# A change to a kernel

A Trainium2 kernel in raw Bass. Each change is traced through the code before it is run; then its result is given, and at the end why.

## The inputs

From the reference program:

~~~python
kernel_name = 'mk_dlrm_tower_d1_rec_r8_09a21f'
~~~

The reference program's inputs, by name, type and shape:

~~~text
dense_ctx: float32 [1024, 16]
ids: int32 [1024, 32]
tbl_0: float32 [1000, 64]
tbl_1: float32 [1000, 64]
tbl_2: float32 [12500, 64]
tbl_3: float32 [1250, 64]
tbl_4: float32 [125000, 64]
tbl_5: float32 [125000, 64]
tbl_6: float32 [1000, 64]
tbl_7: float32 [1250, 64]
tbl_8: float32 [125000, 64]
tbl_9: float32 [1000, 64]
tbl_10: float32 [12500, 64]
tbl_11: float32 [12500, 64]
tbl_12: float32 [1000, 64]
tbl_13: float32 [1250, 64]
tbl_14: float32 [1250, 64]
tbl_15: float32 [1250, 64]
tbl_16: float32 [12500, 64]
tbl_17: float32 [12500, 64]
tbl_18: float32 [1250, 64]
tbl_19: float32 [1000, 64]
tbl_20: float32 [1250, 64]
tbl_21: float32 [12500, 64]
tbl_22: float32 [12500, 64]
tbl_23: float32 [1000, 64]
tbl_24: float32 [1250, 64]
tbl_25: float32 [1250, 64]
tbl_26: float32 [12500, 64]
tbl_27: float32 [1000, 64]
tbl_28: float32 [1000, 64]
tbl_29: float32 [1000, 64]
tbl_30: float32 [1000, 64]
tbl_31: float32 [1000, 64]
W_top1: float32 [512, 512]
b_top1: float32 [512]
W_top2: float32 [512, 256]
b_top2: float32 [256]
W_top3: float32 [256, 1]
L0_rec_W: float32 [496, 64, 64]
~~~

## The kernel

This version passes the check below. Parts that the changes do not touch are left out, as marked.

~~~python
from contextlib import ExitStack
import numpy as np
import concourse.bass as bass
from concourse import mybir
ALU = mybir.AluOpType
ACT = mybir.ActivationFunctionType
AX = mybir.AxisListType
F32 = mybir.dt.float32
P = 128
B = 1024
F = 32
D = 64
FP = F // 2
BANK = 512
QB = 256
QUARTERS = B // QB
QT = QB // P
TILES = B // P
NPAIR = F * (F - 1) // 2
NCTX = 16
CHUNKS = 4
SUMS = 64
H1, H2 = 512, 256
MLP_SUMS = H1 // P + H2 // P + 1
# ... lines 25 to 39 stand in the diff
    return first_pair(i) + j - i - 1
def w_base(m):
    return sum(F - 2 * a for a in range(m))
W_COLUMNS = w_base(FP)
def row_chunks(m):
    return [] if m > 10 else {3: [12, 8], 2: [12, 7], 1: [12, 8], 0: [12, 7]}.get(m, [12])
# ... lines 46 to 63 stand in the diff
                else:
                    columns.append(("columns", q, (single, (m, ks[-1]))))
# ... lines 66 to 84 stand in the diff
                    m = x[2] + 2 * g + 1 - r
                    index[z_row(2 * a + g // 2) + r, g % 2] = pair(2 * m, 2 * m + 1)
            continue
        for half, (m, k) in enumerate(x[2]):
            for odd in (0, 1):
                for j in (0, 1):
                    index[z_row(2 * a + odd) + j, half] = pair(2 * m + odd, 2 * k + j)
    of = np.zeros(2 * P, np.int32)
    for n, (m, c) in enumerate(ROW_UNITS):
        for odd in (0, 1):
            for j in range(8):
                of[16 * n + 8 * odd + j] = pair(2 * m + odd, 2 * c + j)
# ... lines 97 to 175 stand in the diff
    with ctx:
        def sb(name, shape, dt=F32):
            return ctx.enter_context(nc.sbuf_tensor(name, shape, dt))
        def sem(name):
            return ctx.enter_context(nc.semaphore(name))
        ids_sb = sb("ids_sb", [P, TILES, F], mybir.dt.int32)
        w1_index_sb = sb("w1_index_sb", [P, CHUNKS], mybir.dt.int32)
        rows = sb("rows", [P, 2 * QT, F * D])
        w_sb = sb("w_sb", [P, W_COLUMNS, D])
        X = sb("X", [P, 2 * FP, QB])
        column_products = sb("column_products", [P, COLUMN_PRODS, 2, BANK])
        row_products = sb("row_products", [P, ROW_PRODS, 2, BANK])
        ident = sb("ident", [P, P])
        ones_window = sb("ones_window", [P, 62])
        z_nat = sb("z_nat", [P, 2 * QT, 2 * P])
        z = sb("z", [P, CHUNKS, QB])
        h1 = sb("h1", [P, H1 // P, QB])
        h2 = sb("h2", [P, H2 // P, QB])
        y = sb("y", [1, QB])
        w1_sb = sb("w1_sb", [P, CHUNKS, H1])
        w2_sb = sb("w2_sb", [P, H1 // P, H2])
        w3_sb = sb("w3_sb", [P, H2 // P])
        b1_sb = sb("b1_sb", [P, H1 // P])
        b2_sb = sb("b2_sb", [P, H2 // P])
        left = ctx.enter_context(nc.psum_tensor("left", [P, RING, 2, BANK], F32))
        turned = ctx.enter_context(nc.psum_tensor("turned", [P, BANK], F32))
        z_sum = ctx.enter_context(nc.psum_tensor("z_sum", [P, BANK], F32))
        ids_loaded = sem("ids_loaded")
        index_loaded = sem("index_loaded")
        context_loaded = [sem(f"context_loaded{b}") for b in (0, 1)]
# ... lines 206 to 212 stand in the diff
        transposed = sem("transposed")
        copied = sem("copied")
        projected = sem("projected")
        multiplied = sem("multiplied")
        dve_summed = sem("dve_summed")
        act_summed = sem("act_summed")
        summed = sem("summed")
        z_copied = sem("z_copied")
        layer_summed = sem("layer_summed")
        layer_copied = sem("layer_copied")
        y_stored = sem("y_stored")
        slot, freed = {}, []
        turn, turn_freed = {}, []
        copies = {}
        for what, n in plan:
            if what == "work":
                slot[what, n] = len(freed)
                freed.append((multiplied, n + 1))
            elif what in ("x", "zT", "wT"):
                turn[what, n] = len(turn_freed)
                copies[what, n] = len(copies) + 1
                turn_freed.append((copied, len(copies)))
            elif what == "early":
                for piece in (0, 1):
                    slot[what, piece] = len(freed)
                    freed.append((layer_copied, MLP_SUMS * n + 2 * piece + 2))
            elif what == "layer1" and n[0] < QUARTERS - 1 and n[1] % 2 == 0 or what == "layer2" and n[1] == 0 or what == "layer3":
                turn[what, n] = len(turn_freed)
                turn_freed.append((layer_copied, MLP_SUMS * n[0] + {"layer1": n[1] + 2, "layer2": 6, "layer3": 7}[what]))
        def claim(eng, n):
            if n >= RING:
                eng.wait_ge(*freed[n - RING])
            return n % RING
# ... lines 246 to 269 stand in the diff
        def least_field(x):
            return min(m for m, k in x[2]) if x[0] == "columns" else x[3] if x[0] == "rows" else x[2]
        block = ctx.enter_context(nc.Block())
        @block.sync
        def _(sp):
            sp.dma_start(ids_sb[:, :, :], ids.rearrange("(t p) f -> p t f", p=P)).then_inc(ids_loaded, 16)
            for m in range(FP - 1, -1, -1):
                for i in (2 * m, 2 * m + 1):
                    if i < F - 1:
                        a, pairs, odd = first_pair(i), F - 1 - i, i % 2
                        column = w_base(m) + 1 + odd
                        sp.dma_start(w_sb[D * odd:D * odd + D, column:column + pairs, :],
                                     W[a:a + pairs].rearrange("p d e -> d p e")).then_inc(w_loaded[m], 16)
                if m == FP // 2:
                    sp.dma_start(w1_index_sb[:, :], w1_index).then_inc(index_loaded, 16)
            context = dense_ctx.rearrange("(q t p) f -> q p t f", p=P, t=QT)
            for q in (0, 1):
                sp.dma_start(z_nat[:, QT * q:QT * (q + 1), 2 * P - NCTX:], context[q]).then_inc(context_loaded[q], 16)
            sp.dma_start(w2_sb[:, :, :], W2.rearrange("(c p) n -> p c n", p=P)).then_inc(mlp_loaded, 16)
            with nc.allow_non_contiguous_dma(reason="a few hundred words"):
                sp.dma_start(w3_sb[:, :], W3.rearrange("(c p) n -> p (c n)", p=P)).then_inc(mlp_loaded, 16)
                sp.dma_start(b1_sb[:, :], b1.rearrange("(c p) -> p c", p=P)).then_inc(mlp_loaded, 16)
                sp.dma_start(b2_sb[:, :], b2.rearrange("(c p) -> p c", p=P)).then_inc(mlp_loaded, 16)
            for q in range(QUARTERS):
                sp.wait_ge(layer_copied, MLP_SUMS * (q + 1))
                sp.dma_start(out[q * QB:(q + 1) * QB, :].rearrange("b o -> o b"), y[:, :]).then_inc(y_stored, 16)
                if q + 2 < QUARTERS:
                    sp.dma_start(z_nat[:, q % 2 * QT:(q % 2 + 1) * QT, 2 * P - NCTX:],
                                 context[q + 2]).then_inc(context_loaded[q % 2], 16)
            sp.wait_ge(y_stored, 16 * QUARTERS)
        @block.gpsimd
        def _(pool):
            nc.gpsimd.memset(ident[:, :], 0.0).then_inc(ident_zeroed, 1)
            pool.wait_ge(ident_zeroed, 1)
            nc.gpsimd.affine_select(out=ident[:, :], in_=ident[:, :], compare_op=ALU.not_equal, fill=1.0, base=0,
                                    pattern=[[-1, P]], channel_multiplier=1).then_inc(ident_ready, 1)
            pool.wait_ge(ids_loaded, 16)
            for q in range(QUARTERS):
                if q >= 2:
                    pool.wait_ge(multiplied, work_of_quarter[q - 2])
                if q == 1:
                    pool.wait_ge(index_loaded, 16)
                    for c in range(CHUNKS):
                        pool.indirect_dma_start(
# ... lines 314 to 326 stand in the diff
            dve.wait_ge(window_ready, 1)
            nc.vector.memset(ones_window[0:D, 30:31], 1.0).then_inc(window_ready, 1)
            nc.vector.memset(ones_window[D:P, 31:32], 1.0).then_inc(window_ready, 1)
            def multiply(w):
                dve.wait_ge(projected, w + 1)
                x, s = work[w], slot["work", w] % RING
                q = x[1]
                if x[0] != "rows":
                    a = columns_before[w]
                    to, of = column_products[:, a % COLUMN_PRODS, :, :], left[:, s, :, :]
                    if a >= COLUMN_PRODS:
                        dve.wait_ge(summed, 2 * (a - COLUMN_PRODS + 1))
                    if x[0] == "own":
                        for r in (0, 1):
                            part, n = slice(D * r, D * r + D), q % 2 * FP + x[2] + 1 - r
                            ins = nc.vector.tensor_tensor(to[part].rearrange("p o (g b) -> p (o g) b", b=QB),
                                                          of[part].rearrange("p o (g b) -> p (o g) b", b=QB),
                                                          X[part, n:n + 7:2, :], ALU.mult)
                        ins.then_inc(multiplied, 1)
                        return
                    (m, k), (m2, k2) = x[2]
                    n = q % 2 * FP + k
                    if k == k2:
                        nc.vector.tensor_tensor(to.rearrange("p o (g b) -> p (o g) b", b=QB),
                                                of.rearrange("p o (g b) -> p (o g) b", b=QB),
                                                X[:, n:n + 1, :].to_broadcast([P, 4, QB]), ALU.mult).then_inc(multiplied, 1)
                    else:
                        nc.vector.tensor_tensor(to, of, X[:, n:n + 2, :].rearrange("p g b -> p (g b)").unsqueeze(1).to_broadcast(
                            [P, 2, BANK]), ALU.mult).then_inc(multiplied, 1)
                    return
                n = rows_before[w]
                if n >= ROW_PRODS:
                    wait_row_sums(dve, n - ROW_PRODS + 1)
                t, c = x[2] % (2 * QT), x[4]
                nc.vector.tensor_tensor(row_products[:, n % ROW_PRODS, :, :], left[:, s, :, :],
                                        rows[:, t:t + 1, 2 * D * c:2 * D * (c + 4)].to_broadcast([P, 2, BANK]),
                                        ALU.mult).then_inc(multiplied, 1)
            def row_sum(w):
                x, n = work[w], rows_before[w]
                dve.wait_ge(multiplied, w + 1)
                z_nat_free(dve, x[1])
                column = 16 * ROW_UNITS.index(x[3:5])
                nc.vector.tensor_reduce(z_nat[:, x[2] % (2 * QT), column:column + 16],
                                        row_products[:, n % ROW_PRODS, :, :].rearrange("p o (j d) -> p (o j) d", d=D),
                                        AX.X, ALU.add).then_inc(dve_summed, 1)
            for what, n in plan:
                if what == "work":
                    multiply(n)
                elif what == "rowsum":
                    row_sum(n)
# ... lines 377 to 390 stand in the diff
                    ins = nc.scalar.activation(w_sb[D:P, w_base(m) + 1, :], turned[0:D, D * i:D * (i + 1)], ACT.Copy)
                ins.then_inc(copied, 1)
            def row_sum(w, o):
                x, n = work[w], rows_before[w]
                act.wait_ge(multiplied, w + 1)
                z_nat_free(act, x[1])
                for j in range(8):
                    tile, column = x[2] % (2 * QT), 16 * ROW_UNITS.index(x[3:5]) + 8 * o + j
                    product = row_products[:, n % ROW_PRODS, o, j * D:(j + 1) * D]
                    ins = nc.scalar.activation(product, product, ACT.Copy, accum_out=z_nat[:, tile, column:column + 1])
                if o:
                    ins.then_inc(act_summed, 1)
            def z_free(q):
                if q:
                    act.wait_ge(layer_summed, MLP_SUMS * (q - 1) + H1 // P)
            def copy_z_sum(q):
                act.wait_ge(summed, SUMS * (q + 1))
                z_free(q)
                nc.scalar.activation(z[:, 0:2, :], z_sum[:, :].rearrange("p (c b) -> p c b", b=QB),
                                     ACT.Copy).then_inc(z_copied, 1)
            def copy_zT(q):
                act.wait_ge(transposed, copies["zT", q])
                z_free(q)
                nc.scalar.activation(z[:, 2:4, :], turned[:, :].rearrange("p (c b) -> p c b", b=QB),
                                     ACT.Copy).then_inc(copied, 1)
            def relu(what, q, n):
                act.wait_ge(mlp_loaded, 64)
                if what == "layer1":
                    bank = left[:, slot["early", n // 2] % RING, n % 2, 0:QB] if q == QUARTERS - 1 else turned[:, n % 2 * QB:n % 2 * QB + QB]
                    to, bias, sums = h1, b1_sb, n + 1
                else:
                    bank, to, bias, sums = turned[:, n * QB:n * QB + QB], h2, b2_sb, H1 // P + n + 1
                if what == "layer2" or q < QUARTERS - 1:
                    sums += 1 - n % 2
                act.wait_ge(layer_summed, MLP_SUMS * q + sums)
                nc.scalar.activation(to[:, n, :], bank, ACT.Relu, bias=bias[:, n:n + 1]).then_inc(layer_copied, 1)
            for what, n in plan:
                if what == "x":
                    copy_x(n)
                elif what == "wT":
                    copy_wT(n)
                elif what in ("rowsum0", "rowsum1"):
                    row_sum(n, what == "rowsum1")
                elif what == "sum" and n % SUMS == SUMS - 1:
                    copy_z_sum(n // SUMS)
                elif what == "zT":
                    copy_zT(n)
                elif what in ("layer1", "layer2") and n[1] % 2:
                    relu(what, n[0], n[1] - 1)
                    relu(what, *n)
                elif what == "layer3":
                    act.wait_ge(layer_summed, MLP_SUMS * (n[0] + 1))
                    if n[0]:
                        act.wait_ge(y_stored, 16 * n[0])
                    nc.scalar.activation(y[:, :], turned[0:1, 0:QB], ACT.Copy).then_inc(layer_copied, 1)
# ... lines 446 to 461 stand in the diff
            def transpose_w(n):
                claim_turned(pe, turn["wT", n])
                for i, m in enumerate(range(15 - 8 * n, 7 - 8 * n, -2)):
                    pe.wait_ge(w_loaded[m], 32 if m < FP - 1 else 16)
                    ins = nc.tensor.transpose(turned[0:D, D * i:D * (i + 1)], w_sb[0:D, w_base(m) + 1, :], ident[0:D, 0:D])
# ... lines 467 to 473 stand in the diff
                        column = QB * c + P * t
                        ins = nc.tensor.transpose(turned[:, column:column + P], z_nat[:, q % 2 * QT + t, P * c:P * c + P], ident[:, :])
                ins.then_inc(transposed, 1)
            def weights(odd, m, k, n):
                column = w_base(m) + 2 * (k - m)
                return w_sb[D * odd:D * odd + D, column:column + n, :].rearrange("p a e -> p (a e)")
# ... lines 480 to 489 stand in the diff
                if x[0] == "columns":
                    for g, (m, k) in enumerate(x[2]):
                        for odd in (0, 1):
                            ins = nc.tensor.matmul(left[:, s, odd, QB * g:QB * (g + 1)], weights(odd, m, k, 2),
                                                   X[D * odd:D * odd + D, q % 2 * FP + m, :], start=True, stop=True)
                elif x[0] == "rows":
                    t, m, c = x[2] % QT, x[3], x[4]
                    for odd in (0, 1):
                        ins = nc.tensor.matmul(left[:, s, odd, :], X[D * odd:D * odd + D, q % 2 * FP + m, P * t:P * (t + 1)],
                                               weights(odd, m, c, 8), start=True, stop=True)
                else:
                    pe.wait_ge(copied, copies["wT", 1 - x[2] // 8])
                    for g in range(4):
                        for o in (0, 1):
                            m, part, to = x[2] + 2 * g + o, slice(D * o, D * o + D), slice(D - D * o, P - D * o)
                            ins = nc.tensor.matmul(left[to, s, g // 2, g % 2 * QB:(g % 2 + 1) * QB], w_sb[part, w_base(m) + 1, :],
                                                   X[part, q % 2 * FP + m, :], start=True, stop=True)
                ins.then_inc(projected, 1)
            def reduce(v):
                w = column_work[v // 2]
                if v == 0:
                    pe.wait_ge(window_ready, 3)
                pe.wait_ge(multiplied, w + 1)
                if v % SUMS == 0 and v:
                    pe.wait_ge(z_copied, v // SUMS)
                r, t = v % 4, v % SUMS // 4
                nc.tensor.matmul(z_sum[32 * r:32 * r + 32, :], ones_window[:, 30 - 2 * t:62 - 2 * t],
                                 column_products[:, v // 2 % COLUMN_PRODS, v % 2, :],
                                 start=(t == 0), stop=(t == SUMS // 4 - 1)).then_inc(summed, 1)
            def layer1(q, n, chunks, begins, ends):
                pe.wait_ge(w1_loaded, 16 * CHUNKS)
                if 2 in chunks:
                    pe.wait_ge(copied, copies["zT", q])
                if 0 in chunks:
                    pe.wait_ge(z_copied, q + 1)
                if q == QUARTERS - 1:
                    use = slot["early", n // 2]
                    bank = left[:, claim(pe, use) if begins and n % 2 == 0 else use % RING, n % 2, 0:QB]
                else:
                    if n % 2 == 0:
                        claim_turned(pe, turn["layer1", (q, n)])
                    bank = turned[:, n % 2 * QB:n % 2 * QB + QB]
                for c in chunks:
                    ins = nc.tensor.matmul(bank, w1_sb[:, c, n * P:(n + 1) * P], z[:, c, :],
                                           start=(begins and c == chunks[0]), stop=(ends and c == chunks[-1]))
                if ends:
                    ins.then_inc(layer_summed, 1)
            def layer2(q, n):
                pe.wait_ge(mlp_loaded, 64)
                if n == 0:
                    claim_turned(pe, turn["layer2", (q, n)])
                for c in range(H1 // P):
                    if n == 0:
                        pe.wait_ge(layer_copied, MLP_SUMS * q + c + 1)
                    ins = nc.tensor.matmul(turned[:, n * QB:(n + 1) * QB], w2_sb[:, c, n * P:(n + 1) * P], h1[:, c, :],
                                           start=(c == 0), stop=(c == H1 // P - 1))
                ins.then_inc(layer_summed, 1)
            def layer3(q):
                claim_turned(pe, turn["layer3", (q, 0)])
                for c in range(H2 // P):
                    pe.wait_ge(layer_copied, MLP_SUMS * q + H1 // P + c + 1)
                    ins = nc.tensor.matmul(turned[0:1, 0:QB], w3_sb[:, c:c + 1], h2[:, c, :],
                                           start=(c == 0), stop=(c == H2 // P - 1))
                ins.then_inc(layer_summed, 1)
            column_work = [w for w, x in enumerate(work) if x[0] != "rows"]
            for what, n in plan:
                if what == "x":
                    transpose_x(n)
                elif what == "work":
                    project(n)
                elif what == "sum":
                    reduce(n)
                elif what == "zT":
                    transpose_z(n)
                elif what == "wT":
                    transpose_w(n)
                elif what == "early":
                    for i in range(H1 // P):
                        layer1(n, i, [2, 3], True, False)
                elif what == "layer1":
                    layer1(*n, *(([0, 1], False, True) if n[0] == QUARTERS - 1 else ([2, 3, 0, 1], True, True)))
                elif what == "layer2":
                    layer2(*n)
                elif what == "layer3":
                    layer3(n[0])
def kernel(**inputs):
# ... lines 576 to 579 left out
    def given(name, a):
        a = np.ascontiguousarray(a)
        arrays[f"in_{name}_dram"] = a
        return nc.dram_tensor(f"in_{name}_dram", a.shape, mybir.dt.from_np(a.dtype), kind="ExternalInput").ap()
    tables = [given(f"tbl_{f}", inputs[f"tbl_{f}"]) for f in range(F)]
    args = [given(n, inputs[n]) for n in ("L0_rec_W", "W_top1", "b_top1", "W_top2", "b_top2", "W_top3")]
    ctx_and_ids = [given(n, inputs[n]) for n in ("dense_ctx", "ids")]
    index = given("w1_rows", w1_rows())
    out = nc.dram_tensor("out_0_dram", (B, 1), F32, kind="ExternalOutput").ap()
    dlrm_tower(nc, *ctx_and_ids, tables, *args, index, out)
    r = _run(nc, [arrays], core_ids=[0])
    return r.results[0]["out_0_dram"]
~~~

## The check

Each version is built for the chip and then run in the instruction-level simulator with its race detector on. The run must end, and the outputs must be finite and agree with the reference within bounds. A version can fail by a data race, a semaphore race, a deadlock, NaN or inf, wrong values, a read of memory that it has not written, or a refusal by the build. The simulator fills memory that was never written with NaN and refuses most reads of bytes that still belong to an earlier tile.

## Change 1, to the kernel above

~~~diff
--- before.py
+++ after.py
@@ -25,15 +25,15 @@
 RING = 3
 LAG = 2
 TURN = 8
-COLUMN_PRODS = 7
-ROW_PRODS = 4
-FIRST_BATCHES = [4, 2] + [1] * 10
-SECOND_BATCHES = [4, 2, 2, 2, 2, 2, 2]
-X_AHEAD = 6
-X_APART = 4
-MLP_AT = [("zT", 5), (("layer1", 0), 10), (("layer1", 1), 11), (("layer1", 2), 17), (("layer1", 3), 18),
-          (("layer2", 0), 25), (("layer2", 1), 26), (("layer3", 0), 32)]
-EARLY = range(10, 3, -1)
+COLUMN_PRODS = 6
+ROW_PRODS = 5
+BATCHES = [2, 2, 2, 1, 1, 1, 1, 2, 2, 2]
+MLP_STAGES = [("zT", 0), ("layer1", 0), ("layer1", 1), ("layer1", 2), ("layer1", 3), ("layer2", 0), ("layer2", 1), ("layer3", 0)]
+MLP_APART = 3
+WORK, OWN, SUM, SET, TRANSPOSE, LAYER, SWITCH, RELOAD = 0.87, 1.85, 0.215, 0.15, 0.12, 1.72, 0.1, 0.12
+MULTIPLY, ROWSUM_DVE, ROWSUM_ACT, COPY, RELU, SIGNAL = 1.23, 1.23, 3.9, 0.6, 0.47, 0.12
+GATHER, LANDING, W_FIRST, W_PAIR = 5.0, 9.5, 6.0, 0.1
+ACT_SLACK, DVE_SLACK, MARGIN, NEAR, LAST_LEAD = 0.5, 0.6, 1.0, 0.3, 0.15
 def first_pair(i):
     return sum(F - 1 - a for a in range(i))
 def pair(i, j):
@@ -46,18 +46,14 @@
 def column_groups(m):
     return [k for k in range(m + 1, FP) if not any(c <= k < c + 4 for c in row_chunks(m))]
 ROW_UNITS = [(m, c) for m in range(FP - 1, -1, -1) for c in row_chunks(m)]
-def merged(a, b):
-    placed = [((i + 0.5) / len(c), x) for c in (a, b) for i, x in enumerate(c)]
-    return [x for _, x in sorted(placed, key=lambda p: p[0])]
 def make_work():
-    work = [("rows", 0, 0, m, c) for m in EARLY for c in row_chunks(m)]
-    begin = {}
+    columns, rows = [], []
     for q in range(QUARTERS):
         single = None
         for m in range(FP - 1, -1, -1):
-            begin[q, m] = len(work)
             ks = column_groups(m)
-            columns = []
+            if m % 8 == 0:
+                columns.append(("own", q, m))
             if len(ks) % 2:
                 if single is None:
                     single = (m, ks[-1])
@@ -66,19 +62,15 @@
                     single = None
                 ks = ks[:-1]
             columns += [("columns", q, ((m, k), (m, k + 1))) for k in reversed(ks[::2])]
-            rows = [("rows", q, QT * q + t, m, c) for c in row_chunks(m) for t in range(QT)]
-            rows = [x for x in rows if x not in work[:len(EARLY)]]
-            if m % 8 == 0:
-                columns.insert(0, ("own", q, m))
-            work += rows + columns if (q, m) == (QUARTERS - 1, 0) else merged(rows, columns)
-    return work, begin
-def column_slots():
-    return [w for w in make_work()[0] if w[1] == 0 and w[0] != "rows"]
+            rows += [("rows", q, QT * q + t, m, c) for c in row_chunks(m) for t in range(QT)]
+    return columns, rows
+COLUMN_PIECES = len(make_work()[0]) // QUARTERS
+ROW_PIECES = len(make_work()[1]) // QUARTERS
 def z_row(v):
     return 32 * (v % 4) + 2 * (v % SUMS // 4)
 def w1_rows():
     index = np.zeros((P, CHUNKS), np.int32)
-    for a, x in enumerate(column_slots()):
+    for a, x in enumerate(make_work()[0][:COLUMN_PIECES]):
         if x[0] == "own":
             for g in range(4):
                 for r in (0, 1):
@@ -97,79 +89,213 @@
     of[2 * P - NCTX:] = NPAIR + np.arange(NCTX)
     index[:, 2:] = of.reshape(2, P).T
     return index
-def summed_by_dve(n, rows_in_all):
-    return n % 3 == 0 or n >= rows_in_all - 2
+def make_batches():
+    batches = []
+    for q in range(QUARTERS):
+        m = FP
+        for n in BATCHES if q == 0 else [2] * (FP // 2):
+            batches.append((q, list(range(m - 1, m - 1 - n, -1))))
+            m -= n
+    return batches
+class Order:
+    def __init__(self):
+        self.columns, self.rows = make_work()
+        self.batches = make_batches()
+        self.plan, self.work = [], []
+        self.pe = self.dve = self.act = self.bank = 0.0
+        self.fill, self.held = None, False
+        self.end = []
+        self.left = [0.0] * RING
+        self.column_work, self.row_work, self.waiting = [], [], []
+        self.row_end, self.sum_end, self.z_end = {}, {}, {}
+        self.sums = self.batch = 0
+        self.x_ready = {}
+        self.mlp, self.stage, self.mlp_ready, self.mlp_work = 0, 0, 0.0, -99
+        self.w_ready, t = {}, W_FIRST
+        for m in range(FP - 1, -1, -1):
+            t += (2 * (F - 1 - 2 * m) - 1) * W_PAIR
+            self.w_ready[m] = t
+    def done(self, q):
+        return len(self.column_work) >= COLUMN_PIECES * (q + 1) and len(self.row_work) >= ROW_PIECES * (q + 1)
+    def landed(self, q, m):
+        if q < 2:
+            return GATHER * (FP * q + FP - m) + LANDING
+        if not self.done(q - 2):
+            return None
+        begin = max(GATHER * FP * q, max(e for e, x in zip(self.end, self.work) if x[1] == q - 2))
+        return max(begin + GATHER * (FP - m), GATHER * (FP * q + FP - m)) + LANDING
+    def on_pe(self, what, begin, length):
+        late = begin > self.pe + 0.01
+        self.pe = max(begin, self.pe) + (SWITCH if what != self.fill else RELOAD if late else 0) + length
+        self.fill = what
+    def on_act(self, length):
+        self.act = max(self.act, self.pe + SIGNAL) + length
+        return self.act
+    def by_act(self, n):
+        self.act = max(self.act, self.end[self.row_work[n]] + SIGNAL) + ROWSUM_ACT
+        self.row_end[n] = self.act
+        self.plan += [("rowsum0", self.row_work[n]), ("rowsum1", self.row_work[n])]
+    def by_dve(self, n):
+        self.dve = max(self.dve, self.end[self.row_work[n]] + SIGNAL) + ROWSUM_DVE
+        self.row_end[n] = self.dve
+        self.plan.append(("rowsum", self.row_work[n]))
+    def sum_rows(self, now, limit):
+        while self.waiting:
+            ready = self.end[self.row_work[self.waiting[0]]] + SIGNAL
+            if max(self.act, ready) <= now + ACT_SLACK:
+                self.by_act(self.waiting.pop(0))
+            elif max(self.dve, ready) + ROWSUM_DVE <= limit + DVE_SLACK:
+                self.by_dve(self.waiting.pop(0))
+            else:
+                return
+    def force_rows(self):
+        n = self.waiting.pop(0)
+        ready = self.end[self.row_work[n]] + SIGNAL
+        (self.by_dve if max(self.dve, ready) + ROWSUM_DVE <= max(self.act, ready) + ROWSUM_ACT else self.by_act)(n)
+    def x_candidate(self):
+        if self.batch < len(self.batches) and not self.held:
+            q, fields = self.batches[self.batch]
+            rows = self.landed(q, fields[-1])
+            if rows is not None:
+                return max(rows, self.bank) + SIGNAL
+        return None
+    def sum_candidate(self):
+        a = self.sums // 2
+        if a + TURN // 2 > len(self.column_work) or self.end[self.column_work[a + TURN // 2 - 1]] + SIGNAL > self.pe + NEAR:
+            return None
+        q = self.sums // SUMS
+        return max(self.pe, self.z_end[q - 1] + SIGNAL) if self.sums % SUMS == 0 and q else self.pe
+    def mlp_candidate(self):
+        q = self.mlp
+        if q == QUARTERS or q == QUARTERS - 1 and self.stage:
+            return None
+        what, n = MLP_STAGES[self.stage]
+        if what == "zT":
+            rows = ROW_PIECES * (q + 1)
+            if len(self.row_work) < rows or any(r < rows for r in self.waiting):
+                return None
+            ready = max(self.row_end[r] for r in range(rows))
+        elif (what, n) == ("layer1", 0):
+            if q not in self.z_end:
+                return None
+            ready = max(self.z_end[q], self.mlp_ready)
+        else:
+            ready = self.mlp_ready
+        if n % 2 == 0:
+            if len(self.work) - self.mlp_work < MLP_APART:
+                return None
+            ready = max(ready, self.bank)
+        return max(ready + SIGNAL + NEAR, self.pe)
+    def column_candidate(self):
+        n = len(self.column_work)
+        if n == len(self.columns) or n >= COLUMN_PRODS and 2 * (n - COLUMN_PRODS) + 1 not in self.sum_end:
+            return None
+        kind, q, of = self.columns[n]
+        ms = [m for m, k in of] if kind == "columns" else range(of, of + 8)
+        if (q, min(ms)) not in self.x_ready:
+            return None
+        ready = max(self.x_ready[q, min(ms)], self.left[len(self.work) % RING]) + SIGNAL
+        return max([self.pe, ready] + [self.w_ready[m] for m in ms])
+    def row_candidate(self):
+        n = len(self.row_work)
+        if n == len(self.rows):
+            return None
+        q, m = self.rows[n][1], self.rows[n][3]
+        if (q, m) not in self.x_ready or q > len(self.column_work) // COLUMN_PIECES + 1 or q - 2 >= self.mlp and self.stage == 0:
+            return None
+        ready = max(self.x_ready[q, m], self.left[len(self.work) % RING]) + SIGNAL
+        if n >= ROW_PRODS:
+            if n - ROW_PRODS not in self.row_end:
+                return None
+            ready = max(ready, self.row_end[n - ROW_PRODS] - WORK)
+        return max(self.pe, ready, self.w_ready[m])
+    def take_x(self, begin):
+        q, fields = self.batches[self.batch]
+        self.on_pe("x", begin, SET + 2 * len(fields) * TRANSPOSE)
+        self.plan.append(("x", self.batch))
+        self.bank = self.on_act(COPY)
+        for m in fields:
+            self.x_ready[q, m] = self.bank
+        self.batch += 1
+    def take_sum(self, begin):
+        self.on_pe("sum", begin, TURN * SUM)
+        for v in range(self.sums, self.sums + TURN):
+            self.plan.append(("sum", v))
+            self.sum_end[v] = self.pe
+        self.sums += TURN
+        if self.sums % SUMS == 0:
+            self.z_end[self.sums // SUMS - 1] = self.on_act(COPY)
+    def take_mlp(self, begin):
+        what, n = MLP_STAGES[self.stage]
+        self.on_pe("x", begin, {"zT": SET + 4 * TRANSPOSE, "layer3": LAYER / 2}.get(what, LAYER))
+        self.plan.append((what, self.mlp if what == "zT" else (self.mlp, n)))
+        self.held = what not in ("zT", "layer3") and n % 2 == 0
+        if not self.held:
+            self.bank = self.mlp_ready = self.on_act(COPY if what in ("zT", "layer3") else 2 * RELU)
+            self.mlp_work = len(self.work)
+        else:
+            self.mlp_ready = self.pe
+        self.stage += 1
+        if self.stage == len(MLP_STAGES):
+            self.mlp, self.stage = self.mlp + 1, 0
+    def take_work(self, x, begin):
+        length = OWN if x[0] == "own" else WORK
+        self.on_pe(x[0] == "own", begin, length)
+        self.sum_rows(max(begin, self.pe - length), self.pe + SIGNAL)
+        w, n = len(self.work), len(self.row_work)
+        begin = max(self.dve, self.pe + SIGNAL)
+        if x[0] == "rows" and n >= ROW_PRODS:
+            begin = max(begin, self.row_end[n - ROW_PRODS])
+        self.dve = begin + (2 if x[0] == "own" else 1) * MULTIPLY
+        self.work.append(x)
+        self.end.append(self.dve)
+        self.left[w % RING] = self.dve
+        self.plan.append(("work", w))
+        if x[0] == "rows":
+            self.waiting.append(n)
+            self.row_work.append(w)
+        else:
+            self.column_work.append(w)
+    def next(self):
+        found = {"x": self.x_candidate(), "sum": self.sum_candidate(), "mlp": self.mlp_candidate(),
+                 "row": self.row_candidate(), "column": self.column_candidate()}
+        found = {what: begin for what, begin in found.items() if begin is not None}
+        if not found:
+            if self.waiting:
+                self.force_rows()
+                return True
+            return False
+        delay = {what: begin + (MARGIN if what == "x" else 0) for what, begin in found.items()}
+        soon = max(self.pe + NEAR / 2, min(delay.values()) + NEAR / 6)
+        found = {what: begin for what, begin in found.items() if delay[what] <= soon}
+        if "x" in found:
+            self.take_x(found["x"])
+        elif "sum" in found:
+            self.take_sum(found["sum"])
+        elif "mlp" in found:
+            self.take_mlp(found["mlp"])
+        else:
+            ahead = len(self.row_work) / ROW_PIECES - len(self.column_work) / COLUMN_PIECES
+            lead = LAST_LEAD if len(self.row_work) >= ROW_PIECES * (QUARTERS - 1) else 0
+            if "row" in found and ("column" not in found or ahead <= lead):
+                self.take_work(self.rows[len(self.row_work)], found["row"])
+            else:
+                self.take_work(self.columns[len(self.column_work)], found["column"])
+        return True
 def make_plan():
-    work, begin = make_work()
-    batches, need = [], []
-    for t, sizes in ((0, FIRST_BATCHES), (1, SECOND_BATCHES)):
-        m = FP
-        for n in sizes:
-            fields = list(range(m - 1, m - 1 - n, -1))
-            batches.append((0, fields, [t]))
-            need.append(begin[0, fields[0]] if t else next((w for w, x in enumerate(work) if x[3] in fields), 0)
-                        if fields[0] in EARLY or fields[-1] in EARLY else 0 if fields[0] > 10 else len(EARLY))
-            m -= n
-    for q in range(1, QUARTERS):
-        for m in range(FP - 1, 0, -2):
-            batches.append((q, [m, m - 1], [0, 1]))
-            need.append(begin[q, m])
-    at, later = {}, len(work) + X_APART
-    for n in range(len(batches) - 1, -1, -1):
-        q, fields, ts = batches[n]
-        w = need[n]
-        if q or 1 in ts:
-            w = max(min(w - (X_AHEAD if q else 2), later - (X_APART if q else 1)), 0)
-            w = max(w, len(EARLY) - 1) if not q else w
-        later = w
-        at.setdefault(w, []).insert(0, n)
-    slots = [w for w, x in enumerate(work) if x[0] != "rows"]
-    row_work = [w for w, x in enumerate(work) if x[0] == "rows"]
-    stages = {}
-    for q in range(1, QUARTERS):
-        for what, n in MLP_AT:
-            stages[begin[q, FP - 1] + n] = (what, q - 1) if what == "zT" else (what[0], (q - 1, what[1]))
-    own = [w for w, x in enumerate(work) if x[0] == "own"]
-    plan, sums, waiting = [], 0, []
-    def row_sums(most):
-        while len(waiting) > most:
-            plan.append(("rowsum", waiting.pop(0)))
-    def sum_up_to(n):
-        nonlocal sums
-        while sums < n:
-            plan.append(("sum", sums))
-            sums += 1
-    for w, x in enumerate(work):
-        if w in (own[0] - 3, own[1] - 3):
-            plan.append(("wT", 0 if w == own[0] - 3 else 1))
-        plan += [("x", n) for n in at.get(w, [])]
-        if w in stages:
-            if stages[w][0] == "zT":
-                row_sums(0)
-            plan.append(stages[w])
-        if w in at or w in stages:
-            row_sums(max(len(waiting) - 1, 0))
-        if w in row_work and row_work.index(w) >= ROW_PRODS:
-            row_sums(sum(v > row_work[row_work.index(w) - ROW_PRODS] for v in waiting))
-        plan.append(("work", w))
-        for back, half in ((1, 0), (2, 1)):
-            if w - back in row_work:
-                n = row_work.index(w - back)
-                if not summed_by_dve(n, len(row_work)):
-                    plan.append((f"rowsum{half}", w - back))
-                elif half == 0:
-                    waiting.append(w - back)
-        row_sums(1)
-        ready = 2 * sum(s <= w - LAG for s in slots)
-        if ready - sums >= TURN:
-            sum_up_to(sums + TURN)
-            row_sums(0)
-    row_sums(0)
-    plan += [("zT", QUARTERS - 1), ("early", QUARTERS - 1)]
-    sum_up_to(2 * len(slots))
-    last = QUARTERS - 1
+    order = Order()
+    while order.next():
+        pass
+    plan, last = order.plan, QUARTERS - 1
+    if ("zT", last) not in plan:
+        plan.append(("zT", last))
+    plan.append(("early", last))
+    plan += [("sum", v) for v in range(order.sums, SUMS * QUARTERS)]
     plan += [("layer1", (last, n)) for n in range(4)] + [("layer2", (last, n)) for n in range(2)] + [("layer3", (last, 0))]
-    return plan, work, batches
+    own = [w for w, x in enumerate(order.work) if x[0] == "own"][:2]
+    for n, w in enumerate(own):
+        plan.insert(plan.index(("work", w - 3)), ("wT", n))
+    return plan, order.work, order.batches
 def dlrm_tower(nc, dense_ctx, ids, tables, W, W1, b1, W2, b2, W3, w1_index, out):
     plan, work, batches = make_plan()
     ctx = ExitStack()
@@ -206,7 +332,7 @@
         w1_loaded = sem("w1_loaded")
         mlp_loaded = sem("mlp_loaded")
         w_loaded = [sem(f"w_loaded{m}") for m in range(FP)]
-        rows_gathered = [[sem(f"rows_gathered{t}_{m}") for m in range(FP)] for t in range(2 * QT)]
+        rows_gathered = [[sem(f"rows_gathered{b}_{m}") for m in range(FP)] for b in (0, 1)]
         ident_zeroed = sem("ident_zeroed")
         ident_ready = sem("ident_ready")
         window_ready = sem("window_ready")
@@ -246,24 +372,22 @@
         def claim_turned(eng, n):
             if n:
                 eng.wait_ge(*turn_freed[n - 1])
-        x_ready = {(q, m): copies["x", n] for n, (q, fields, ts) in enumerate(batches) for m in fields}
-        first_ready = {m: copies["x", n] for n, (q, fields, ts) in enumerate(batches) if ts == [0] for m in fields}
+        x_ready = {(q, m): copies["x", n] for n, (q, fields) in enumerate(batches) for m in fields}
         columns_before, rows_before = [], []
         for x in work:
             n = len(columns_before)
             columns_before.append(sum(a[0] != "rows" for a in work[:n]))
             rows_before.append(sum(a[0] == "rows" for a in work[:n]))
-        rows_in_all = sum(x[0] == "rows" for x in work)
-        work_of_quarter = [sum(x[1] <= q for x in work) for q in range(QUARTERS)]
-        ROWS_IN_QUARTER = len(ROW_UNITS) * QT
-        def on_dve(n):
-            return summed_by_dve(n, rows_in_all)
+        row_work = [w for w, x in enumerate(work) if x[0] == "rows"]
+        dve_sums = [n for what, n in plan if what == "rowsum"]
+        act_sums = [n for what, n in plan if what == "rowsum1"]
+        work_of_quarter = [max(w + 1 for w, x in enumerate(work) if x[1] <= q) for q in range(QUARTERS)]
         def wait_row_sums(eng, n):
-            by_dve = sum(on_dve(i) for i in range(n))
-            if by_dve:
-                eng.wait_ge(dve_summed, by_dve)
-            if n - by_dve:
-                eng.wait_ge(act_summed, n - by_dve)
+            last = row_work[n - 1]
+            for by, pieces in ((dve_summed, dve_sums), (act_summed, act_sums)):
+                done = sum(w <= last for w in pieces)
+                if done:
+                    eng.wait_ge(by, done)
         def z_nat_free(eng, q):
             if q >= 2:
                 eng.wait_ge(transposed, copies["zT", q - 2])
@@ -314,13 +438,13 @@
                             out=w1_sb[:, c, :], out_offset=None, in_=W1,
                             in_offset=bass.IndirectOffsetOnAxis(ap=w1_index_sb[:, c:c + 1], axis=0),
                         ).then_inc(w1_loaded, 16)
-                pairs = [(m, t) for m in range(FP - 1, -1, -1) for t in range(QT)]
-                for m, t in sorted(pairs, key=lambda a: a[1]) if q == 0 else pairs:
-                    for f in (2 * m, 2 * m + 1):
-                        pool.indirect_dma_start(
-                            out=rows[:, q % 2 * QT + t, f * D:(f + 1) * D], out_offset=None, in_=tables[f],
-                            in_offset=bass.IndirectOffsetOnAxis(ap=ids_sb[:, QT * q + t, f:f + 1], axis=0),
-                        ).then_inc(rows_gathered[q % 2 * QT + t][m], 16)
+                for m in range(FP - 1, -1, -1):
+                    for t in range(QT):
+                        for f in (2 * m, 2 * m + 1):
+                            pool.indirect_dma_start(
+                                out=rows[:, q % 2 * QT + t, f * D:(f + 1) * D], out_offset=None, in_=tables[f],
+                                in_offset=bass.IndirectOffsetOnAxis(ap=ids_sb[:, QT * q + t, f:f + 1], axis=0),
+                            ).then_inc(rows_gathered[q % 2][m], 16)
         @block.vector
         def _(dve):
             nc.vector.memset(ones_window[:, :], 0.0).then_inc(window_ready, 1)
@@ -377,14 +501,13 @@
         @block.scalar
         def _(act):
             def copy_x(n):
-                q, fields, ts = batches[n]
+                q, fields = batches[n]
                 act.wait_ge(transposed, copies["x", n])
                 if q >= 2:
                     act.wait_ge(multiplied, work_of_quarter[q - 2])
-                a, b, wide = q % 2 * FP + fields[-1], q % 2 * FP + fields[0] + 1, P * len(ts)
-                nc.scalar.activation(X[:, a:b, P * ts[0]:P * ts[0] + wide],
-                                     turned[:, 0:wide * (b - a)].rearrange("p (k b) -> p k b", b=wide),
-                                     ACT.Copy).then_inc(copied, 1)
+                a, b = q % 2 * FP + fields[-1], q % 2 * FP + fields[0] + 1
+                ins = nc.scalar.activation(X[:, a:b, :], turned[:, 0:QB * (b - a)].rearrange("p (k b) -> p k b", b=QB), ACT.Copy)
+                ins.then_inc(copied, 1)
             def copy_wT(n):
                 act.wait_ge(transposed, copies["wT", n])
                 for i, m in enumerate(range(15 - 8 * n, 7 - 8 * n, -2)):
@@ -446,16 +569,15 @@
         @block.tensor
         def _(pe):
             def transpose_x(n):
-                q, fields, ts = batches[n]
+                q, fields = batches[n]
                 if n == 0:
                     pe.wait_ge(ident_ready, 1)
                 for m in fields:
-                    for t in ts:
-                        pe.wait_ge(rows_gathered[q % 2 * QT + t][m], 16 * 2 * (q // 2 + 1))
+                    pe.wait_ge(rows_gathered[q % 2][m], 16 * 2 * QT * (q // 2 + 1))
                 claim_turned(pe, turn["x", n])
                 for m in fields:
-                    for t in ts:
-                        column = P * len(ts) * (m - fields[-1]) + P * (t - ts[0])
+                    for t in range(QT):
+                        column = QB * (m - fields[-1]) + P * t
                         ins = nc.tensor.transpose(turned[:, column:column + P],
                                                   rows[:, q % 2 * QT + t, 2 * D * m:2 * D * (m + 1)], ident[:, :])
                 ins.then_inc(transposed, 1)
@@ -467,7 +589,7 @@
                 ins.then_inc(transposed, 1)
             def transpose_z(q):
                 pe.wait_ge(context_loaded[q % 2], 16 * (q // 2 + 1))
-                wait_row_sums(pe, ROWS_IN_QUARTER * (q + 1))
+                wait_row_sums(pe, ROW_PIECES * (q + 1))
                 claim_turned(pe, turn["zT", q])
                 for c in (0, 1):
                     for t in range(QT):
@@ -480,10 +602,7 @@
             def project(w):
                 x = work[w]
                 q, s = x[1], claim(pe, slot["work", w])
-                if x[0] == "rows" and x[2] == 0:
-                    pe.wait_ge(copied, first_ready[x[3]])
-                else:
-                    pe.wait_ge(copied, x_ready[q, least_field(x)])
+                pe.wait_ge(copied, x_ready[q, least_field(x)])
                 if q == 0:
                     for m in [m for m, k in x[2]] if x[0] == "columns" else [x[3]] if x[0] == "rows" else range(x[2], x[2] + 8):
                         pe.wait_ge(w_loaded[m], 32 if m < FP - 1 else 16)
~~~

### Trace

1. The hunks, in order.
   - Constants: `COLUMN_PRODS` 7→6, `ROW_PRODS` 4→5, new `BATCHES`, and timing estimates.
   - `make_work` returns separate `columns` and `rows` lists. `w1_rows` reads the first `COLUMN_PIECES` columns.
   - `Order` and `make_plan` build one total order of x, work, sum, rowsum, zT and layer entries by a greedy host-side model.
   - `rows_gathered` goes from 4x16 semaphores to 2x16.
   - `x_ready`, `row_work`, `dve_sums`, `act_sums`, `work_of_quarter` and `wait_row_sums` are recomputed.
   - Gathers loop m, t, f. `copy_x` and `transpose_x` always cover both tiles in `turned`.
   - `transpose_z` waits for `ROW_PIECES * (q + 1)`. `project` loses its `first_ready` branch.

2. Space. Column products lose 2*512*4 = 4096 bytes per partition and row products gain 4096, so the sum is unchanged. PSUM holds 3*2 + 1 + 1 = 8 banks, as before.

3. Piece counts. `row_chunks` gives one chunk for m = 10..4 (7) and two for m = 3..0 (8), so 15 units and `ROW_PIECES` = 30. Their 15*16 = 240 columns of `z_nat` plus 16 context columns make 256. `SUMS` = 64 is two sums for each of 32 columns per quarter. The own piece is appended first for m%8==0, where `insert(0)` had put it, so the z_row mapping is unchanged.

4. Gathers. Each (parity, m) semaphore gets QT*2 = 4 DMAs of 16, so 64 per quarter. `transpose_x` waits for `16 * 2 * QT * (q // 2 + 1)`: 64 for q=0, 128 for q=2. That is the full total. Could quarter 2's increments meet quarter 0's wait? The pool first waits for `multiplied >= work_of_quarter[0]`. Those multiplies follow projected, copied and transposed for every field of quarter 0, hence its waits. Closed.

5. Is `work_of_quarter` right when quarters interleave? It is `max(w + 1 ...)` over x[1] <= q, so it covers the last such work even with quarter q+1 rows mixed in. Those rows need only gathers issued earlier. x of quarter q enters the plan only after `done(q - 2)` in `landed`, so every work that `copy_x` waits for is already in the plan. No cycle, and X and rows of q-2 are dead by then.

6. x batches. `BATCHES` sums to 2+2+2+1+1+1+1+2+2+2 = 16. Two fields take 2*256 = 512 columns, one bank of `turned`. The copy `turned[:, 0:QB * (b - a)]` matches `column = QB * (m - fields[-1]) + P * t`. Batches descend, so waiting for the least field covers the larger k and c that DVE reads from X and `rows`.

7. Row products. Row n=5 waits with `wait_row_sums(dve, 1)`, so last = row_work[0]. Each list counts entries w <= last. `waiting` is popped from the front, so both lists ascend and each engine increments in list order. `row_candidate` demands `n - ROW_PRODS` in `row_end`, so those sums precede the work. ACT increments only after o=1, which `by_act` emits right after o=0. A middle row, n=60, waits for rows 0..55; the last, n=119, for rows 0..114. Closed.

8. Column products. Column a=6 waits for `summed` 2, column 10 for 10. `column_candidate` requires `2 * (n - COLUMN_PRODS) + 1 not in self.sum_end` to be false, so the sums come first in the plan. Sums come four columns at a time: at six columns, sums of 0..3 are possible; at ten, 4..7. A ring of 6 is enough.

9. z and z_nat. Row sums of q >= 2 wait for zT(q-2). Rows are barred by `q - 2 >= self.mlp and self.stage == 0`, so zT(q-2) is earlier in the plan. zT(q) requires all 30(q+1) rows placed and none below that waiting. Its context needs layer3(q-2), which the sequential `mlp` counter places first.

10. Can `copy_z_sum(q)` come before layer1(q-1) and block ACT while PE waits for ACT? It waits for `layer_summed` 7(q-1)+4. Layer1 of q-1 becomes possible once zT(q-1) and z_end[q-1] are in, and mlp entries outrank work. With `MLP_APART` = 3, four layer1 entries need under ten works, while 32 more columns are needed for the next z sum. Row progress tracks column progress through `ahead <= lead`. Closed, though it rests on the model's pacing.

11. `turned`. `turn` is assigned in final plan order and each even layer entry claims it, except those of the last quarter's layer1, which use `left`. `held` stops an x between the halves of a pair. The late insertion of wT falls before own pieces of quarter 0, before z_end[0], so no layer pair is open there. About six column pieces precede the first own, so w-3 is not negative.

12. Can the scheduler stop early? `next` returns False if nothing is found and nothing waits; a missing work would break `column_work[v // 2]`. The delicate test is `sum_candidate`, which needs end + 0.12 <= pe + 0.3 while pe moves only when something is taken. At 126 columns the sums of 120..123 are needed. With DVE as the limit, pe for column 125 is at least end[122] + 0.12 + 0.12 (late) + 0.87 = end[122] + 1.11. end[123] + 0.12 is end[122] + 1.35, below 1.41. If rows are still waiting, `force_rows` drains them and zT(3) becomes a candidate that advances pe. A non-late case within a few hundredths would fail, so a small risk stays.

13. Tail. Quarter 2's MLP has roughly 60 works of quarter 3 beside it and needs about 15, so it is finished before the loop ends. zT(3) is appended if missing, then early, the remaining sums, and the layers. Early slots claim `left` after the last works. `layer1` with [0, 1] waits for z_copied 4. The order is acyclic.

14. Space, legality and ordering close. The riskiest new access is the gather into `rows` for quarter q over mixed-quarter work, closed by `pool.wait_ge(multiplied, work_of_quarter[q - 2])` with the new maximum. What remains is the greedy model's pacing in steps 10 and 12, where no failure was found. The forecast is a pass.

Verdict before the run: it passes the check (chance of passing: 83 in 100).

### Result

The version passed the check. It also gave the right result on a Trainium2 chip.

## Why change 1 passed

A near version failed with a data race:

~~~text
RaceCondition: Single-core race (core 0)
WRITE(rows) without proper synchronization with prior op READ(rows) which is DVE instruction #75, but this WRITE is only synchronized with DVE instructions through #72. The current op is SDMA packets on SWDGE queue 0 (qPoolDynamic) engines 0,1,2,3,4,5,6,7,8,9,10,11,12,13,14,15 (#152 on engine 0).
Prior Instruction I-1116 : DVE TensorTensor wait:S[act_summed]>=19 out=[dt.float32@row_products_set+3072:[[5120, 128], [1, 1024]]] in=[dt.float32@left_set+1024:[[3072, 128], [1, 1024]], dt.float32@rows_set+896:[[8192, 128], [0, 2], [1, 512]]] op=AluOpType.mult  update:S[multiplied]++1
[cut]
~~~

From that version to this one:

~~~diff
--- before.py
+++ after.py
@@ -104,5 +104,5 @@
         self.plan, self.work = [], []
         self.pe = self.dve = self.act = self.bank = 0.0
-        self.fill = None
+        self.fill, self.held = None, False
         self.end = []
         self.left = [0.0] * RING
@@ -154,5 +154,5 @@
         (self.by_dve if max(self.dve, ready) + ROWSUM_DVE <= max(self.act, ready) + ROWSUM_ACT else self.by_act)(n)
     def x_candidate(self):
-        if self.batch < len(self.batches):
+        if self.batch < len(self.batches) and not self.held:
             q, fields = self.batches[self.batch]
             rows = self.landed(q, fields[-1])
@@ -230,5 +230,6 @@
         self.on_pe("x", begin, {"zT": SET + 4 * TRANSPOSE, "layer3": LAYER / 2}.get(what, LAYER))
         self.plan.append((what, self.mlp if what == "zT" else (self.mlp, n)))
-        if what in ("zT", "layer3") or n % 2:
+        self.held = what not in ("zT", "layer3") and n % 2 == 0
+        if not self.held:
             self.bank = self.mlp_ready = self.on_act(COPY if what in ("zT", "layer3") else 2 * RELU)
             self.mlp_work = len(self.work)
@@ -381,5 +382,5 @@
         dve_sums = [n for what, n in plan if what == "rowsum"]
         act_sums = [n for what, n in plan if what == "rowsum1"]
-        work_of_quarter = [sum(x[1] <= q for x in work) for q in range(QUARTERS)]
+        work_of_quarter = [max(w + 1 for w, x in enumerate(work) if x[1] <= q) for q in range(QUARTERS)]
         def wait_row_sums(eng, n):
             last = row_work[n - 1]
~~~

The riskiest place is reuse of `rows`. Gathers of quarter q overwrite quarter q-2's half after `pool.wait_ge(multiplied, work_of_quarter[q - 2])`. `multiplied` counts every piece in DVE order, and `Order` mixes the rows of one quarter with columns of the quarter before or after, so a threshold must be a position in that order.

The near version used `sum(x[1] <= q for x in work)`. For q=0 that is 32 column pieces plus 30 row pieces, 62. Once quarter 1 pieces stand among the first 62, some quarter 0 pieces come later, and the wait passes before their reads. The message shows this: the SWDGE write to `rows` is ordered only through DVE #72, while TensorTensor #75 still reads `rows_set+896`. Read as elements, 896 is tile slot 0 with `2 * D * c` at c=7, a row piece.

`max(w + 1 for w, x in enumerate(work) if x[1] <= q)` takes the last such piece, so every read precedes the gather. The kernel before the change kept quarters contiguous in `work`, so there the count equalled the last position. `copy_x` uses the same threshold before overwriting `X`. The deciding rule, that a semaphore wait covers only the increments it counts, follows from the code and the message. The chip run also gave the right result.

The trace in hindsight. The forecast was right. Step 5 decided it: `max(w + 1 ...)` covers the last work of a quarter even with later rows mixed in, the very line whose count form raced. Recounted: step 12 has a false figure. Column 123 is the own piece of quarter 3 for m = 0 (four column pieces follow it), and `take_work` gives an own piece 2 * `MULTIPLY`, so end[123] + 0.12 is at least end[122] + 2.58, not 1.35, and the comparison with 1.41 does not show that the sums of 120..123 become available. Step 9 is incomplete: its guard `q - 2 >= self.mlp and self.stage == 0` alone does not bar rows when q-2 exceeds `mlp` at a later stage; the actual plan had no such failure. Steps 10, 12 and 13 rested on estimates of the host model's pacing ("under ten works", 1.35 against 1.41, "about 15"); the pass settles that this deterministic plan completes, not that other timing constants would.

To carry over. When a change interleaves work that used to run group by group, check every semaphore threshold computed as a count of a group's items: where that semaphore's own increments now come from several groups mixed, it must become the position of the group's last item among those increments in the new order.
